# A change to a kernel

A Trainium2 kernel in Tile for eight cores. Each change is traced through the code before it is run; then its result is given, and at the end why.

## The inputs

From the reference program:

~~~python
kernel_name = 'mk_vit_tower_cls_d1_tok_img768_r4_6610c6'
~~~

The reference program's inputs, by name, type and shape, before any split over the cores:

~~~text
x: bfloat16 [128, 224, 224, 3]
cls_tok: bfloat16 [1, 1, 192]
L0_tok_gamma: bfloat16 [3840]
L0_tok_beta: bfloat16 [3840]
L0_tok_W: bfloat16 [3840, 192]
L0_tok_b: bfloat16 [192]
L0_attn_w_in: bfloat16 [192, 768]
L0_attn_b_in: bfloat16 [768]
L0_attn_w_filt: bfloat16 [64, 192]
L0_attn_b_filt: bfloat16 [192]
L0_attn_w_short: bfloat16 [192, 1, 3]
L0_attn_b_short: bfloat16 [192]
L0_attn_w_out: bfloat16 [192, 192]
L0_attn_b_out: bfloat16 [192]
L0_ffn_weights_in: bfloat16 [21, 192]
L0_ffn_weights_out: bfloat16 [21, 192]
~~~

## The kernel

This version passes the check below.

~~~python
import numpy as np
import ml_dtypes
import concourse.bass as bass
import concourse.tile as tile
from concourse import mybir
from concourse.libnrt import PhysicalAddress
from concourse.replica_groups import get_dma_mask_from_physical, logical_to_physical_core_id
BF = mybir.dt.bfloat16
HF = mybir.dt.float16
F32 = mybir.dt.float32
ACT = mybir.ActivationFunctionType
ALU = mybir.AluOpType
AX = mybir.AxisListType
NB = 16
CH = 8
NT = 112
D = 192
H = 96
F = 3840
RW = 680
KT = 8
SP = 200
NJ = 25
TL = 99
PW = 296
GC = 32
NG = D // GC
EPS_TOK = 1e-3
EPS_LN = 1e-5
def input_shard_spec():
    return {"x": (("core_a", "core_b", "hbm"), None, None, None)}
def _consts():
    bf = ml_dtypes.bfloat16
    ident = np.eye(128, dtype=np.float32).astype(bf)
    sel = np.zeros((120, 2, 162), np.float32)
    cnt = np.zeros((18, 54), np.float32)
    for j in range(16):
        for s in range(5):
            for c in range(3):
                row = (j * 5 + s) * 3 + c
                dj = {1: -1, 2: 1}.get(s, 0)
                di = {3: -1, 4: 1}.get(s, 0)
                sel[row // 2, row % 2, (di + 1) * 54 + 3 * (j + dj + 1) + c] = 1.0
                for i in range(16):
                    cnt[i + di + 1, 3 * (j + dj + 1) + c] += 1.0
    sel = sel.astype(bf).reshape(120, 324)
    cn = np.zeros((1024,), np.float32)
    cn[:972] = cnt.reshape(-1)
    cn = np.ascontiguousarray(cn.reshape(8, 128).T)
    basis = np.zeros((65, 394), np.float32)
    ff = np.arange(64, dtype=np.float32)
    for k in range(197):
        basis[:64, 295 - k] = np.sin((np.float32(k) * ff / np.float32(64)).astype(np.float32))
        basis[64, 295 - k] = 1.0
    mask = np.zeros((112, 2), np.float32)
    for p in range(112):
        mask[p, 0] = 0.0 if p % 14 == 0 else 1.0
        mask[p, 1] = 0.0 if p % 14 == 13 else 1.0
    return ident, sel, cn, basis, mask
def kernel(tc, ins, outs):
    nc = tc.nc
    out = outs[0]
    x = ins["x"]
    ident_np, sel_np, cn_np, basis_np, mask_np = _consts()
    c_ident = nc.inline_tensor(ident_np, name="c_ident")
    c_sel = nc.inline_tensor(sel_np, name="c_sel")
    c_cn = nc.inline_tensor(cn_np, name="c_cn")
    c_basis = nc.inline_tensor(basis_np, name="c_basis")
    c_mask = nc.inline_tensor(mask_np, name="c_mask")
    rd = nc.dram_tensor("rd_filt", [D, 394], HF)
    from contextlib import ExitStack
    with ExitStack() as es:
        cst = es.enter_context(tc.tile_pool(name="cst", bufs=1))
        work = es.enter_context(tc.tile_pool(name="work", bufs=2))
        small = es.enter_context(tc.tile_pool(name="small", bufs=4))
        psum = es.enter_context(tc.tile_pool(name="psum", bufs=2, space=bass.MemoryType.PSUM))
        def pt():
            return psum.tile([128, 1024], BF, name="pt")
        def pm():
            return psum.tile([128, 512], F32, name="pm")
        def p2():
            return psum.tile([128, 1024], BF, name="p2")
        def p2h():
            return psum.tile([128, 1024], HF, name="p2")
        def pt_f():
            return psum.tile([128, 512], F32, name="pt")
        def p2_f():
            return psum.tile([128, 512], F32, name="p2")
        def pa():
            return psum.tile([128, 512], F32, name="pa")
        late = es.enter_context(tc.tile_pool(name="late", bufs=1))
        ph1 = tc.tile_pool(name="ph1", bufs=1)
        xpool = ph1.__enter__()
        px0 = tc.tile_pool(name="px0", bufs=1, side="right")
        x0pool = px0.__enter__()
        early = tc.tile_pool(name="early", bufs=1)
        epool = early.__enter__()
        gb_raw = epool.tile([16, 2, 240], BF, name="gb_raw")
        nc.scalar.dma_start(out=gb_raw[:, 0, :], in_=ins["L0_tok_gamma"][:].rearrange("(t p) -> t p", p=240))
        nc.scalar.dma_start(out=gb_raw[:, 1, :], in_=ins["L0_tok_beta"][:].rearrange("(t p) -> t p", p=240))
        sel = epool.tile([120, 2, 162], BF, name="sel")
        nc.scalar.dma_start(out=sel[:].rearrange("p a b -> p (a b)"), in_=c_sel[:, :])
        ident = cst.tile([128, 128], BF, name="ident")
        nc.sync.dma_start(out=ident[:], in_=c_ident[:, :])
        wraw = epool.tile([120, 16, 2, D], BF, name="wraw")
        wsrc = ins["L0_tok_W"][:, :].rearrange("(t p u) e -> p t (u e)", p=120, u=2)
        for q in range(2):
            eng = nc.sync if q == 0 else nc.scalar
            eng.dma_start(out=wraw[:, q * 8:(q + 1) * 8, :, :].rearrange("p t u e -> p t (u e)"), in_=wsrc[:, q * 8:(q + 1) * 8, :])
        mask = cst.tile([112, 2], F32, name="mask")
        nc.scalar.dma_start(out=mask[:], in_=c_mask[:, :])
        cn = cst.tile([128, KT], F32, name="cn")
        nc.scalar.dma_start(out=cn[:], in_=c_cn[:, :])
        brow = epool.tile([1, D], BF, name="brow")
        nc.scalar.dma_start(out=brow[:], in_=ins["L0_tok_b"][:].unsqueeze(0))
        xt = []
        for c in range(2):
            t = (x0pool if c == 0 else xpool).tile([NT, 18, RW], BF, name="x%d" % c)
            eng = nc.vector if c == 0 else nc.gpsimd
            eng.memset(t[:, 0, :].bitcast(F32), 0.0)
            eng.memset(t[:, 17, :].bitcast(F32), 0.0)
            eng.memset(t[:, 1:17, 0:4].bitcast(F32), 0.0)
            eng.memset(t[:, 1:17, 674:680].bitcast(F32), 0.0)
            xt.append(t)
        for c in range(2):
            t = xt[c]
            src = x[c * CH:(c + 1) * CH, :, :, :].rearrange("b (h r) w c -> (b h) r (w c)", r=16)
            nc.sync.dma_start(out=t[1:NT, 0, 3:675], in_=src[0:NT - 1, 15, :])
            nc.sync.dma_start(out=t[0:NT - 1, 17, 3:675], in_=src[1:NT, 0, :])
            for q in range(2):
                nc.sync.dma_start(out=t[:, 1 + 8 * q:9 + 8 * q, 3:675], in_=src[:, 8 * q:8 * q + 8, :])
        def mask_halo(c):
            t = xt[c]
            nc.vector.tensor_scalar(out=t[:, 0, 3:675], in0=t[:, 0, 3:675], scalar1=mask[:, 0:1], scalar2=None, op0=ALU.mult)
            nc.vector.tensor_scalar(out=t[:, 17, 3:675], in0=t[:, 17, 3:675], scalar1=mask[:, 1:2], scalar2=None, op0=ALU.mult)
        selg = epool.tile([120, 16, 2, 420], BF, name="selg")
        sgf = selg[:].rearrange("p t u m -> p (t u) m")
        nc.gpsimd.memset(sgf[:, :, 0:128].bitcast(F32), 0.0)
        nc.gpsimd.memset(sgf[:, :, 290:420].bitcast(F32), 0.0)
        epst = cst.tile([128, 2], F32, name="epst")
        nc.vector.memset(epst[:, 0:1], EPS_TOK)
        nc.vector.memset(epst[:, 1:2], EPS_LN)
        warm = late.tile([128, 2], F32, name="warm")
        nc.scalar.activation(out=warm[:], in_=epst[:], func=ACT.Sqrt)
        one1 = late.tile([1, 128], BF, name="one1")
        nc.vector.memset(one1[:], 1.0)
        ones = epool.tile([128, 128], HF, name="ones")
        nc.vector.memset(ones[:], 1.0)
        wf_b = epool.tile([65, D], BF, name="wf_b")
        nc.gpsimd.dma_start(out=wf_b[0:64, :], in_=ins["L0_attn_w_filt"][:, :])
        nc.gpsimd.dma_start(out=wf_b[64:65, :], in_=ins["L0_attn_b_filt"][:].unsqueeze(0))
        basis = epool.tile([65, 394], F32, name="basis")
        nc.gpsimd.dma_start(out=basis[:], in_=c_basis[:, :])
        gbp = p2()
        for q in range(2):
            for u in range(2):
                nc.tensor.transpose(gbp[0:120, (2 * q + u) * 16:(2 * q + u + 1) * 16], in_=gb_raw[:, q, u:240:2], identity=ident[0:16, 0:16])
        gf = epool.tile([120, 2, 16], F32, name="gf")
        nc.vector.tensor_copy(out=gf[:].rearrange("p u t -> p (u t)"), in_=gbp[0:120, 0:32])
        bet = epool.tile([120, 2, 16], BF, name="bet")
        nc.scalar.copy(out=bet[:].rearrange("p u t -> p (u t)"), in_=gbp[0:120, 32:64])
        for t in range(16):
            for u in range(2):
                dst = selg[:, t, u, 128:290]
                if t % 2 == 0 or u == 0:
                    nc.vector.tensor_scalar(out=dst, in0=sel[:, u, :], scalar1=gf[:, u, t:t + 1], scalar2=None, op0=ALU.mult)
                else:
                    nc.scalar.activation(out=dst, in_=sel[:, u, :], func=ACT.Copy, scale=gf[:, u, t:t + 1])
        identh = cst.tile([128, 128], HF, name="identh")
        nc.vector.tensor_copy(out=identh[:], in_=ident[:])
        cnf = epool.tile([128, KT], F32, name="cnf")
        nc.vector.tensor_scalar(out=cnf[:], in0=cn[:], scalar1=-1.0 / F, scalar2=None, op0=ALU.mult)
        cnb = cst.tile([128, KT], BF, name="cnb")
        nc.vector.tensor_copy(out=cnb[:], in_=cn[:])
        wc = cst.tile([128, KT, D + 1], HF, name="wc")
        nc.vector.tensor_copy(out=wc[:, :, D], in_=cn[:])
        for k in range(KT):
            pw = pm() if k % 2 == 0 else pa()
            terms = []
            for t in range(16):
                off = 128 * k - 54 * t
                if -128 < off < 162:
                    terms += [(t, 0, 128 + off), (t, 1, 128 + off)]
            for n, (t, u, off) in enumerate(terms):
                nc.tensor.matmul(pw[:, 0:D], lhsT=selg[:, t, u, off:off + 128], rhs=wraw[:, t, u, :], start=(n == 0), stop=(n == len(terms) - 1))
            nc.scalar.copy(out=wc[:, k, 0:D], in_=pw[:, 0:D])
        pS = pm()
        for k in range(KT):
            nc.tensor.matmul(pS[:, 0:D], lhsT=ones[:], rhs=wc[:, k, 0:D], start=(k == 0), stop=(k == KT - 1))
        for k in range(KT):
            nc.vector.scalar_tensor_tensor(out=wc[:, k, 0:D], in0=pS[:, 0:D], scalar=cnf[:, k:k + 1], in1=wc[:, k, 0:D], op0=ALU.mult, op1=ALU.add)
        wf = epool.tile([65, D], F32, name="wf")
        nc.vector.tensor_copy(out=wf[:], in_=wf_b[:])
        c_bc = cst.tile([128, D], F32, name="c_bc")
        def bias_row():
            pC = pa()
            for t in range(16):
                for u in range(2):
                    nc.tensor.matmul(pC[:, 0:D], lhsT=bet[:, u, t:t + 1].to_broadcast([120, 128]), rhs=wraw[:, t, u, :], start=(t + u == 0), stop=False)
            nc.tensor.matmul(pC[:, 0:D], lhsT=one1[:], rhs=brow[:], start=False, stop=True)
            nc.scalar.copy(out=c_bc[:], in_=pC[:, 0:D])
        def filter_table():
            rsb = epool.tile([H, 2, 394], HF, name="rsb")
            for h in range(2):
                ps = pa()
                nc.tensor.matmul(ps[0:H, 0:394], lhsT=wf[:, h * H:(h + 1) * H], rhs=basis[:], start=True, stop=True)
                nc.scalar.copy(out=rsb[:, h, :], in_=ps[0:H, 0:394])
            nc.gpsimd.dma_start(out=rd[:, :].rearrange("(h p) u -> p h u", p=H), in_=rsb[:])
        def load_group(g, pool=None):
            t = (pool or tpool).tile([TL, GC * PW + 32], HF, name="tpan")
            nc.gpsimd.memset(t[:, GC * PW:], 0.0)
            src = bass.AP(rd, g * GC * 394, [[1, TL], [394, GC], [1, PW]])
            nc.sync.dma_start(out=t[:, 0:GC * PW].rearrange("p (d m) -> p d m", m=PW), in_=src)
            return t
        w_in = cst.tile([97, 2, 768], BF, name="w_in")
        nc.gpsimd.dma_start(out=w_in[0:96, :, :], in_=ins["L0_attn_w_in"][:, :].rearrange("(h p) e -> p h e", p=H))
        nc.gpsimd.dma_start(out=w_in[96:97, 1, :], in_=ins["L0_attn_b_in"][:].unsqueeze(0))
        w_out = cst.tile([97, 2, D], BF, name="w_out")
        nc.gpsimd.dma_start(out=w_out[0:96, :, :], in_=ins["L0_attn_w_out"][:, :].rearrange("(h p) e -> p h e", p=H))
        wsh_b = late.tile([96, 2, 3], BF, name="wsh_b")
        nc.gpsimd.dma_start(out=wsh_b[:], in_=ins["L0_attn_w_short"][:, :, :].rearrange("(h p) o k -> p h (o k)", p=H))
        bsh = late.tile([96, 2, 1], BF, name="bsh")
        nc.gpsimd.dma_start(out=bsh[:, :, 0], in_=ins["L0_attn_b_short"][:].rearrange("(h p) -> p h", p=H), allow_slow_non_contiguous=True)
        nc.gpsimd.dma_start(out=w_out[96:97, 1, :], in_=ins["L0_attn_b_out"][:].unsqueeze(0))
        wi_raw = late.tile([21, D], BF, name="wi_raw")
        nc.gpsimd.dma_start(out=wi_raw[:], in_=ins["L0_ffn_weights_in"][:, :])
        wo4 = cst.tile([128, 4, D], BF, name="wo4")
        nc.gpsimd.memset(wo4[:], 0.0)
        for j in range(4):
            nc.gpsimd.dma_start(out=wo4[32 * j:32 * j + 21, j, :], in_=ins["L0_ffn_weights_out"][:, :])
        cls_b = late.tile([NB, D], BF, name="cls_b")
        nc.gpsimd.dma_start(out=cls_b[:], in_=ins["cls_tok"][0, :, :].broadcast_to([NB, D]))
        wsh = cst.tile([96, 2, 3], F32, name="wsh")
        bshf = cst.tile([96, 2, 1], F32, name="bshf")
        wiT = cst.tile([96, 2, 21], BF, name="wiT")
        def late_weights():
            nc.vector.tensor_copy(out=wsh[:], in_=wsh_b[:])
            nc.vector.tensor_copy(out=bshf[:], in_=bsh[:])
            pst = p2()
            for h in range(2):
                nc.tensor.transpose(pst[0:H, h * 32:h * 32 + 21], in_=wi_raw[:, h * H:(h + 1) * H], identity=ident[0:21, 0:21])
            nc.scalar.copy(out=wiT[:], in_=pst[0:H, 0:64].rearrange("p (h n) -> p h n", n=32)[:, :, 0:21])
        hd = nc.dram_tensor("hd_res", [NB, SP, D], F32)
        XC = 2 + NB * SP + 32
        xnT = cst.tile([97, 2, XC], HF, name="xnT")
        nc.gpsimd.memset(xnT[:, :, 0:1], 0.0)
        nc.gpsimd.memset(xnT[:, :, 1 + NB * SP:], 0.0)
        xv = [xnT[:, h, 1:1 + NB * SP].rearrange("p (b t) -> p b t", t=SP) for h in range(2)]
        for h in range(2):
            nc.gpsimd.memset(xv[h][:, :, 197:200], 0.0)
        xrT = cst.tile([97, 2, NB * 2 * TL + 32], HF, name="xrT")
        nc.gpsimd.memset(xrT[:, :, NB * 2 * TL:], 0.0)
        xrv = [xrT[:, h, 0:NB * 2 * TL].rearrange("p (b i t) -> p b i t", i=2, t=TL) for h in range(2)]
        def ones_row(k):
            if k == 0:
                nc.gpsimd.memset(xnT[96:97, 1, :], 1.0)
            else:
                nc.gpsimd.memset(xrT[96:97, 1, :], 1.0)
                nc.gpsimd.memset(xrv[1][96:97, :, 1, 0:1], 0.0)
        def layernorm(dst, src, np_, eps):
            st = small.tile([128, 6], F32, name="st")
            nc.vector.bn_stats(out=st[0:np_, :], in_=src)
            ag = small.tile([128, 2], F32, name="ag")
            nc.vector.bn_aggr(out=ag[0:np_, :], in_=st[0:np_, :])
            sd = small.tile([128, 1], F32, name="sd")
            nc.scalar.activation(out=sd[0:np_, :], in_=ag[0:np_, 1:2], func=ACT.Sqrt, bias=eps)
            rs = small.tile([128, 1], F32, name="rs")
            nc.vector.reciprocal(out=rs[0:np_, :], in_=sd[0:np_, :])
            nc.gpsimd.tensor_scalar(out=dst, in0=src, scalar1=ag[0:np_, 0:1], scalar2=rs[0:np_, :], op0=ALU.subtract, op1=ALU.mult)
        xc_cls = late.tile([NB, D], HF, name="xc_cls")
        def cls_rows():
            hc = late.tile([NB, 2, D], F32, name="hc")
            nc.vector.memset(hc[:], 0.0)
            nc.vector.tensor_copy(out=hc[:, 0, :], in_=cls_b[:])
            nc.gpsimd.dma_start(out=hd[:, 0, :], in_=hc[:, 0, :])
            nc.gpsimd.dma_start(out=hd[:, 197:200, :], in_=hc[:, 1:2, :].to_broadcast([NB, 3, D]))
            layernorm(xc_cls[:], hc[:, 0, :], NB, epst[0:NB, 1:2])
        def cls_cols():
            pst = p2h()
            for h in range(2):
                nc.tensor.transpose(pst[0:H, h * 16:(h + 1) * 16], in_=xc_cls[:, h * H:(h + 1) * H], identity=identh[0:NB, 0:NB])
                nc.scalar.copy(out=xv[h][0:96, :, 0], in_=pst[0:H, h * 16:(h + 1) * 16])
        panels = []
        x2 = []
        for n in range(4):
            t = xpool.tile([NT, 1024], BF, name="x2_%d" % n)
            nc.gpsimd.memset(t[:, 972:1024], 0.0)
            x2.append(t)
        h0c = [xpool.tile([NT, 14, D], F32, name="h0_%d" % c) for c in range(2)]
        NPAIR = 14
        xTs, sqs = [], []
        for n in range(4):
            for lst, nm in ((xTs, "xT"), (sqs, "sq")):
                t = xpool.tile([128, KT * NT + 16], BF, name="%s%d" % (nm, n))
                nc.gpsimd.memset(t[:, KT * NT:], 0.0)
                lst.append(t)
        st8 = [dict() for _ in range(NPAIR)]
        def compact(s):
            c, w0 = divmod(s * 2, 14)
            for u in range(2):
                ww = w0 + u
                xb = x2[(2 * s + u) % 4]
                ceng = nc.vector if s <= 2 or u == 0 else nc.gpsimd
                ceng.tensor_copy(out=xb[:, 0:972].rearrange("p (r q) -> p r q", q=54), in_=xt[c][:, :, ww * 48:ww * 48 + 54])
        def trans(s, u):
            xb = x2[(2 * s + u) % 4]
            ptile = pt()
            for k in range(KT):
                nc.tensor.transpose(ptile[:, k * NT:(k + 1) * NT], in_=xb[:, k * 128:(k + 1) * 128], identity=ident[0:NT, 0:NT])
            xT, sq = xTs[(2 * s + u) % 4], sqs[(2 * s + u) % 4]
            nc.vector.tensor_copy(out=xT[:, 0:KT * NT], in_=ptile[:, 0:KT * NT])
            nc.scalar.activation(out=sq[:, 0:KT * NT], in_=ptile[:, 0:KT * NT], func=ACT.Square)
            st8[s].setdefault("xT", []).append((xT, sq))
        def mms(s):
            ps = pm() if s % 2 == 0 else pa()
            st8[s]["ps"] = ps
            for u in range(2):
                xT, sq = st8[s]["xT"][u]
                o = u * 200
                for k in range(KT):
                    nc.tensor.matmul(ps[:, o:o + D + 1], lhsT=xT[:, k * NT:k * NT + 128], rhs=wc[:, k, :], start=(k == 0), stop=(k == KT - 1))
                for k in range(KT):
                    nc.tensor.matmul(ps[:, o + 194:o + 195], lhsT=sq[:, k * NT:k * NT + 128], rhs=cnb[:, k:k + 1], start=(k == 0), stop=(k == KT - 1))
        def post_m2(s):
            pv = st8[s]["ps"][0:NT, 0:400].rearrange("p (u e) -> p u e", u=2)
            m2 = small.tile([NT, 2, 1], F32, name="m2")
            nc.scalar.activation(out=m2[:], in_=pv[:, :, D:D + 1], func=ACT.Square, scale=1.0 / F)
            vv = small.tile([NT, 2, 1], F32, name="vv")
            nc.vector.scalar_tensor_tensor(out=vv[:], in0=pv[:, :, 194:195], scalar=1.0 / F, in1=m2[:], op0=ALU.mult, op1=ALU.subtract)
            st8[s]["vv"] = vv
        def post_sd(s):
            sd = small.tile([NT, 2], F32, name="sdt")
            nc.scalar.activation(out=sd[:], in_=st8[s]["vv"][:, :, 0], func=ACT.Sqrt, bias=epst[0:NT, 0:1])
            st8[s]["sd"] = sd
        def post_h0(s):
            c, w0 = divmod(s * 2, 14)
            ps = st8[s]["ps"]
            rs = small.tile([NT, 2], F32, name="rst")
            nc.vector.reciprocal(out=rs[:], in_=st8[s]["sd"][:])
            ag = small.tile([NT, 2, 2], F32, name="agt")
            bs = small.tile([NT, 2, 6], F32, name="bst")
            for u in range(2):
                nc.vector.scalar_tensor_tensor(out=h0c[c][:, w0 + u, :], in0=ps[0:NT, u * 200:u * 200 + D], scalar=rs[:, u:u + 1], in1=c_bc[0:NT, :], op0=ALU.mult, op1=ALU.add)
            for u in range(2):
                nc.vector.bn_stats(out=bs[:, u, :], in_=h0c[c][:, w0 + u, :])
            for u in range(2):
                nc.vector.bn_aggr(out=ag[:, u, :], in_=bs[:, u, :])
            st8[s]["ag"] = ag
        def post_sl(s):
            sl = small.tile([NT, 2], F32, name="slt")
            nc.scalar.activation(out=sl[:], in_=st8[s]["ag"][:, :, 1], func=ACT.Sqrt, bias=epst[0:NT, 1:2])
            st8[s]["sl"] = sl
        def post_xn(s):
            c, w0 = divmod(s * 2, 14)
            rl = small.tile([NT, 2], F32, name="rlt")
            nc.vector.reciprocal(out=rl[:], in_=st8[s]["sl"][:])
            ag = st8[s]["ag"]
            xn = work.tile([NT, 2, D], HF, name="xn", bufs=4)
            for u in range(2):
                nc.gpsimd.tensor_scalar(out=xn[:, u, :], in0=h0c[c][:, w0 + u, :], scalar1=ag[:, u, 0:1], scalar2=rl[:, u:u + 1], op0=ALU.subtract, op1=ALU.mult)
            st8[s]["xn"] = xn
        def fintr(s):
            xn = st8[s]["xn"]
            p2t = p2h()
            for h in range(2):
                for u in range(2):
                    nc.tensor.transpose(p2t[0:H, (2 * h + u) * NT:(2 * h + u + 1) * NT], in_=xn[:, u, h * H:(h + 1) * H], identity=identh[0:NT, 0:NT])
            st8[s]["p2t"] = p2t
        def finev(s):
            c, w0 = divmod(s * 2, 14)
            p2t = st8[s]["p2t"]
            for h in range(2):
                dst = xv[h][0:96, c * CH:(c + 1) * CH, 1:197].rearrange("p b (r w) -> p b r w", w=14)
                for u in range(2):
                    nc.scalar.copy(out=dst[:, :, :, w0 + u], in_=p2t[0:H, (2 * h + u) * NT:(2 * h + u + 1) * NT].rearrange("p (b r) -> p b r", r=14))
            st8[s].clear()
        def finish_chunk(c):
            for h in range(2):
                for i in range(2):
                    src = xv[h][0:96, c * CH:(c + 1) * CH, i * TL:(i + 1) * TL]
                    nc.gpsimd.tensor_copy(out=xrv[h][0:96, c * CH:(c + 1) * CH, i, ::-1], in_=src)
            nc.sync.dma_start(out=hd[c * CH:(c + 1) * CH, 1:197, :].rearrange("b (r w) e -> b r (w e)", w=14), in_=h0c[c][:].rearrange("p w e -> p (w e)"))
        def gates(b):
            A = pa()
            for i in range(2):
                for h in range(2):
                    rows = 96 + h
                    o = (2 * b + i) * TL
                    nc.tensor.matmul(A[:, i * 256:i * 256 + D], lhsT=xrT[0:rows, h, o:o + 128], rhs=w_in[0:rows, h, 0:D], start=(h == 0), stop=(h == 1))
            nc.scalar.copy(out=xp[:, :, :, b], in_=A[0:TL, :].rearrange("p (i e) -> p i e", i=2)[:, :, 0:D])
            zp = [pt_f(), pm(), p2_f()]
            for i in range(2):
                for n in range(3):
                    for h in range(2):
                        rows = 96 + h
                        o = 1 + b * SP + i * TL
                        nc.tensor.matmul(zp[n][:, i * 256:i * 256 + D], lhsT=xnT[0:rows, h, o:o + 128], rhs=w_in[0:rows, h, (n + 1) * D:(n + 2) * D], start=(h == 0), stop=(h == 1))
            zv = [t[0:TL, :].rearrange("p (i e) -> p i e", i=2)[:, :, 0:D] for t in zp]
            sz = work.tile([TL, 2, D], HF, name="sz")
            nc.scalar.activation(out=sz[:], in_=zv[0], func=ACT.Silu)
            t1 = work.tile([TL, 2, D], HF, name="t1")
            nc.vector.tensor_tensor(out=t1[:], in0=zv[1], in1=sz[:], op=ALU.mult)
            nc.vector.tensor_tensor(out=G[:, :, b, :], in0=zv[2], in1=t1[:], op=ALU.mult)
        ET = mybir.EngineType
        order_cm = tc.manual_schedule(engines={ET.PE, ET.Activation, ET.DVE, ET.Pool})
        order_cm.__enter__()
        mask_halo(0)
        compact(0)
        trans(0, 0)
        trans(0, 1)
        compact(1)
        for s in range(NPAIR + 4):
            a1, a2, a4 = 0 <= s - 1 < NPAIR, 0 <= s - 2 < NPAIR, 0 <= s - 4 < NPAIR
            if s == 2:
                filter_table()
            if s == 4:
                early.__exit__(None, None, None)
                mask_halo(1)
            if s == 5:
                cls_rows()
            if s == 7:
                late_weights()
                cls_cols()
            if s in (6, 8):
                ones_row(s // 8)
            if s == 8:
                px0.__exit__(None, None, None)
                seqA_cm = tc.tile_pool(name="seqA", bufs=1, side="right", reuse_waits="tile")
                seqA = seqA_cm.__enter__()
                xp = seqA.tile([TL, 2, D, NB], HF, name="xp")
                G = seqA.tile([TL, 2, NB, D], HF, name="G")
                tcm = tc.tile_pool(name="tpool", bufs=3, side="right", reuse_waits="tile")
                tpool = tcm.__enter__()
            if s in (8, 9, 10):
                panels.append(load_group(len(panels)))
            if s + 2 < NPAIR:
                compact(s + 2)
            if a2:
                post_xn(s - 2)
            if a1:
                post_m2(s - 1)
            if s + 1 < NPAIR:
                trans(s + 1, 0)
            if a1:
                post_sd(s - 1)
            if s + 1 < NPAIR:
                trans(s + 1, 1)
            if a4:
                fintr(s - 4)
            if a1:
                post_h0(s - 1)
            if s < NPAIR:
                mms(s)
            if s == 0:
                bias_row()
            if a4:
                finev(s - 4)
            if a1:
                post_sl(s - 1)
            if s >= 15:
                gates(2 * s - 30)
                gates(2 * s - 29)
            if s - 4 == 6:
                finish_chunk(0)
            if s - 4 == 13:
                finish_chunk(1)
        ph1.__exit__(None, None, None)
        seq = es.enter_context(tc.tile_pool(name="seq", bufs=1, reuse_waits="tile"))
        Cs = []
        for n in range(2):
            C = seq.tile([128, 8, 32], BF, name="fC%d" % n)
            nc.gpsimd.memset(C[:], 0.0)
            Cs.append(C)
        seq2_cm = tc.tile_pool(name="seq2", bufs=1, reuse_waits="tile")
        seq2 = seq2_cm.__enter__()
        tcm2 = tc.tile_pool(name="tpool2", bufs=2, side="right", reuse_waits="tile")
        tpool2 = tcm2.__enter__()
        panels.append(load_group(3, tpool2))
        panels.append(load_group(4, tpool2))
        yT = seq.tile([97, 2, NB, SP], BF, name="yT")
        yf = [yT[:, h, :, :].rearrange("p b t -> p (b t)") for h in range(2)]
        def short_conv(h, q):
            n = 4 * SP
            c0 = q * n
            dst = yf[h][0:96, c0:c0 + n]
            tb = seq.tile([96, 2, n], HF, name="tb", bufs=2)
            nc.vector.tensor_scalar(out=dst, in0=xnT[0:96, h, c0:c0 + n], scalar1=wsh[:, h, 0:1], scalar2=None, op0=ALU.mult)
            nc.vector.tensor_scalar(out=tb[:, 0, :], in0=xnT[0:96, h, c0 + 1:c0 + 1 + n], scalar1=wsh[:, h, 1:2], scalar2=bshf[:, h, :], op0=ALU.mult, op1=ALU.add)
            nc.vector.tensor_scalar(out=tb[:, 1, :], in0=xnT[0:96, h, c0 + 2:c0 + 2 + n], scalar1=wsh[:, h, 2:3], scalar2=None, op0=ALU.mult)
            nc.gpsimd.tensor_tensor(out=tb[:, 0, :], in0=tb[:, 0, :], in1=tb[:, 1, :], op=ALU.add)
            nc.gpsimd.tensor_tensor(out=dst, in0=dst, in1=tb[:, 0, :], op=ALU.add)
        for b in range(6, NB):
            gates(b)
            if b % 2 == 0:
                short_conv(*divmod((b - 6) // 2, 4))
        order_cm.__exit__(None, None, None)
        yp = seq2.tile([TL, 2 * NB * D + 32], BF, name="y")
        nc.gpsimd.memset(yp[:, 2 * NB * D:], 0.0)
        nc.gpsimd.memset(yT[96:97, 1, :, :], 1.0)
        y = yp[:, 0:2 * NB * D].rearrange("p (i b d) -> p i b d", i=2, b=NB)
        def y_cols(h):
            for q in range(4):
                p = pt()
                pv = p[:, 0:800].rearrange("p (b i t) -> p b i t", b=4, i=2)
                for bb in range(4):
                    for i in range(2):
                        o = (i * NB + 4 * q + bb) * D + h * H
                        w = H if h == 0 else 128
                        nc.tensor.transpose(pv[0:w, bb, i, 0:TL], in_=yp[:, o:o + w], identity=ident[0:TL, 0:TL])
                dst = yT[0:96, h, 4 * q:4 * q + 4, 0:198].rearrange("p b (i t) -> p b i t", i=2)
                nc.vector.tensor_tensor(out=dst, in0=pv[0:96, :, :, 0:TL], in1=dst, op=ALU.add)
        for g in range(NG):
            if g == 5:
                y_cols(0)
            if g >= 5:
                panels.append(load_group(g))
            P = panels[g]
            for e in range(2):
                if g in (1, 2) and 5 + 2 * (g - 1) + e < 8:
                    short_conv(1, 1 + 2 * (g - 1) + e)
                cp = pm() if e == 0 else pa()
                for dd in range(GC // 2):
                    d = g * GC + e * (GC // 2) + dd
                    m0 = (e * (GC // 2) + dd) * PW + 99
                    o = dd * 2 * NB
                    nc.tensor.matmul(cp[:, o:o + 2 * NB], lhsT=P[:, m0:m0 + 128], rhs=xp[:, :, d, :], start=True, stop=False)
                    nc.tensor.matmul(cp[:, o:o + NB], lhsT=P[:, m0 - TL:m0 - TL + 128], rhs=xp[:, 1, d, :], start=False, stop=False)
                    nc.tensor.matmul(cp[:, o + NB:o + 2 * NB], lhsT=P[:, m0 + TL:m0 + TL + 128], rhs=xp[:, 0, d, :], start=False, stop=True)
                c0 = g * GC + e * (GC // 2)
                cv = cp[0:TL, :].rearrange("p (d i b) -> p i d b", i=2, b=NB)
                for i in range(2):
                    nc.vector.tensor_tensor(
                        out=y[:, i, :, c0:c0 + GC // 2].rearrange("p b d -> p d b"),
                        in0=cv[:, i, :, :],
                        in1=G[:, i, :, c0:c0 + GC // 2].rearrange("p b d -> p d b"), op=ALU.mult)
        y_cols(1)
        tcm2.__exit__(None, None, None)
        tcm.__exit__(None, None, None)
        seqA_cm.__exit__(None, None, None)
        fin = es.enter_context(tc.tile_pool(name="fin", bufs=1, side="right", reuse_waits="tile"))
        hs = fin.tile([128, NJ, D], F32, name="hs")
        hdv = hd[:, :, :].rearrange("b (q j) e -> (b q) j e", j=NJ)
        for j0, j1 in ((19, 25), (0, 6), (6, 12), (12, 19)):
            nc.sync.dma_start(out=hs[:, j0:j1, :], in_=hdv[:, j0:j1, :])
        SPAN = 127 * NJ + 1
        def out_proj(ps, j):
            for h in range(2):
                nc.tensor.matmul(ps, lhsT=yf[h][0:96 + h, j:j + SPAN:NJ], rhs=w_out[0:96 + h, h, :], start=(h == 0), stop=(h == 1))
        def s0(j, m, pool):
            ps = pm()
            for u in range(m):
                out_proj(ps[:, u * 256:u * 256 + D], j + u)
            hv = hs[:, j:j + m, :]
            nc.vector.tensor_tensor(out=hv, in0=ps[:, :].rearrange("p (u e) -> p u e", u=2)[:, 0:m, 0:D], in1=hv, op=ALU.add)
            ag = small.tile([128, 2, 2], F32, name="ag3")
            for u in range(m):
                bs = small.tile([128, 6], F32, name="bs3")
                nc.vector.bn_stats(out=bs[:], in_=hs[:, j + u, :])
                nc.vector.bn_aggr(out=ag[:, u, :], in_=bs[:])
            sl = small.tile([128, 2], F32, name="sl3")
            nc.scalar.activation(out=sl[:, 0:m], in_=ag[:, 0:m, 1], func=ACT.Sqrt, bias=epst[:, 1:2])
            rl = small.tile([128, 2], F32, name="rl3")
            nc.vector.reciprocal(out=rl[:, 0:m], in_=sl[:, 0:m])
            nm = small.tile([128, 2], F32, name="nm3")
            nc.vector.scalar_tensor_tensor(out=nm[:, 0:m], in0=ag[:, 0:m, 0], scalar=-1.0, in1=rl[:, 0:m], op0=ALU.mult, op1=ALU.mult)
            xc = work.tile([128, 2, D], HF, name="xc", bufs=3)
            for u in range(m):
                if u == 1 and pool:
                    nc.gpsimd.tensor_scalar(out=xc[:, 1, :], in0=hs[:, j + 1, :], scalar1=ag[:, 1, 0:1], scalar2=rl[:, 1:2], op0=ALU.subtract, op1=ALU.mult)
                else:
                    nc.scalar.activation(out=xc[:, u, :], in_=hs[:, j + u, :], func=ACT.Identity, scale=rl[:, u:u + 1], bias=nm[:, u:u + 1])
            return xc
        def s1(xc, m, pl):
            p2t = p2h()
            for u in range(m):
                for h in range(2):
                    nc.tensor.transpose(p2t[0:H, (2 * u + h) * 128:(2 * u + h + 1) * 128], in_=xc[:, u, h * H:(h + 1) * H], identity=identh[:])
            xcT = work.tile([96, 4, 128], HF, name="xcT", bufs=3)
            nc.scalar.copy(out=xcT[:, 0:2 * m, :].rearrange("p a t -> p (a t)"), in_=p2t[0:H, 0:256 * m])
            for u in range(m):
                for h in range(2):
                    nc.tensor.matmul(pl[:, u, :], lhsT=xcT[:, 2 * u + h, :], rhs=wiT[:, h, :], start=(h == 0), stop=(h == 1))
        def fff(C, pl, n):
            V = nc.vector
            A = work.tile([128, 8, 21], F32, name="fA")[:, 0:n]
            g = work.tile([128, 8, 21], F32, name="fg")[:, 0:n]
            M = work.tile([128, 8, 21], F32, name="fM")[:, 0:n]
            T = work.tile([128, 8, 11], F32, name="fT")[:, 0:n]
            S = work.tile([128, 8, 1], F32, name="fS")[:, 0:n]
            Cv = C[:, 0:n, :]
            nc.scalar.activation(out=A, in_=pl, func=ACT.Gelu)
            V.tensor_scalar(out=g, in0=pl, scalar1=0.0, scalar2=None, op0=ALU.is_gt)
            V.tensor_copy(out=M[:, :, 2:3], in_=g[:, :, 0:1])
            V.tensor_scalar(out=M[:, :, 1:2], in0=g[:, :, 0:1], scalar1=-1.0, scalar2=1.0, op0=ALU.mult, op1=ALU.add)
            for lo, hi in ((1, 3), (3, 7), (7, 10)):
                kids = M[:, :, 2 * lo + 1:2 * hi + 1].rearrange("p n (i c) -> p n i c", c=2)
                V.tensor_tensor(out=kids[:, :, :, 1], in0=M[:, :, lo:hi], in1=g[:, :, lo:hi], op=ALU.mult)
                V.tensor_tensor(out=kids[:, :, :, 0], in0=M[:, :, lo:hi], in1=kids[:, :, :, 1], op=ALU.subtract)
            C1 = work.tile([128, 8, 20], F32, name="fC1")[:, 0:n]
            c4 = C1.rearrange("p n (i c) -> p n i c", c=2)
            m4 = M[:, :, 1:21].rearrange("p n (i c) -> p n i c", c=2)
            for ch in range(2):
                V.tensor_tensor(out=c4[:, :, :, ch], in0=m4[:, :, :, ch], in1=A[:, :, 0:10], op=ALU.mult)
            V.tensor_tensor(out=T[:, :, 0:5], in0=A[:, :, 10:15], in1=A[:, :, 20:21].to_broadcast([128, n, 5]), op=ALU.add)
            V.tensor_tensor(out=T[:, :, 0:5], in0=T[:, :, 0:5], in1=M[:, :, 10:15], op=ALU.mult)
            V.tensor_tensor(out=T[:, :, 5:11], in0=A[:, :, 15:21], in1=M[:, :, 15:21], op=ALU.mult)
            V.tensor_reduce(out=S, in_=T, axis=AX.X, op=ALU.add)
            V.scalar_tensor_tensor(out=S, in0=A[:, :, 20:21], scalar=5.0, in1=S, op0=ALU.mult, op1=ALU.add)
            V.tensor_copy(out=Cv[:, :, 1:20], in_=C1[:, :, 0:19])
            V.tensor_tensor(out=Cv[:, :, 20:21], in0=C1[:, :, 19:20], in1=S, op=ALU.add)
        groups = [list(range(8))]
        seq2_cm.__exit__(None, None, None)
        JG = ((21, 4), (0, 4), (4, 6), (10, 6), (16, 5))
        gat = es.enter_context(tc.tile_pool(name="gat", bufs=1, side="right", reuse_waits="tile"))
        ogs = [gat.tile([128, 8, n * D], BF, name="og%d" % g) for g, (_, n) in enumerate(JG)]
        cc = es.enter_context(tc.collective(replica_groups=groups, shared_outs=[t[:] for t in ogs], sems=len(JG)))
        def store(r, src, j0, n):
            dst = out[r * NB:(r + 1) * NB, :, :]
            dv = bass.AP(dst.tensor, dst.offset + j0 * D, [[197 * D, NB], [NJ * D, 8], [1, n * D]])
            nc.sync.dma_start(out=dv, in_=src)
        def send(gi, j0, n, ob):
            og = ogs[gi]
            sem = cc.sems[gi]
            m = max(0, min(n, 22 - j0))
            for arm in tc.SwitchCoreId([mybir.EngineType.Pool, mybir.EngineType.SP], n=128):
                me = arm.logical % 8
                base = arm.logical - me
                phys = [logical_to_physical_core_id(base + r) for r in range(8)]
                to = PhysicalAddress.from_phys(phys[0])
                masks = [get_dma_mask_from_physical(p, phys[0]) for p in phys]
                if me != 0:
                    cc.remote_dma(og[:, me, :], ob[:, 0:n, :].rearrange("p w e -> p (w e)"), remote_sem=sem, pid=to.pnc, routing_id=to.rid, dma_engine_mask=masks[me])
                    continue
                if gi == 0:
                    cc.wait_entry_barrier(synchronizes=[og[:]])
                store(0, ob[:, 0:m, :].rearrange("p w e -> p (w e)"), j0, m)
                cc.wait_inc(sem, sum(bin(k).count("1") for k in masks[1:]), acquire=[og[:]])
                for r in range(1, 8):
                    store(r, og[:, r, 0:m * D], j0, m)
                if m < n:
                    for q in range(7):
                        t0 = q * NJ + j0 + m
                        nc.gpsimd.dma_start(out=out[0:NB, t0:t0 + n - m, :].rearrange("b t e -> b (t e)"), in_=ob[q:128:8, m:n, :].rearrange("p w e -> p (w e)"))
                        nc.gpsimd.dma_start(out=out[NB:, t0:t0 + n - m, :].rearrange("(r b) t e -> b r (t e)", b=NB), in_=og[q:128:8, 1:8, m * D:n * D])
        def finish_group(gi, j0, n, plv):
            C = Cs[gi % 2]
            fff(C, plv, n)
            ob = gat.tile([128, 6, D], BF, name="ob", bufs=5)
            for q in range((n + 3) // 4):
                p2t = p2()
                nc.tensor.transpose(p2t[:, 0:128], in_=C[:, 4 * q:4 * q + 4, :].rearrange("p n c -> p (n c)"), identity=ident[:])
                cT = work.tile([128, 128], BF, name="cT")
                nc.scalar.copy(out=cT[:], in_=p2t[:, 0:128])
                for r in range(0, min(4, n - 4 * q), 2):
                    m = min(2, n - 4 * q - r)
                    jj = 4 * q + r
                    ps = pt_f()
                    for u in range(m):
                        nc.tensor.matmul(ps[:, u * 256:u * 256 + D], lhsT=cT[:], rhs=wo4[:, r + u, :], start=True, stop=True)
                    nc.vector.tensor_tensor(out=ob[:, jj:jj + m, :], in0=ps[:, :].rearrange("p (u e) -> p u e", u=2)[:, 0:m, 0:D], in1=hs[:, j0 + jj:j0 + jj + m, :], op=ALU.add)
            sends.append((gi, j0, n, ob))
        pend = None
        prev = None
        sends = []
        for gi, (j0, n) in enumerate(JG):
            pl = pa()
            plv = pl[:, 0:n * 24].rearrange("p (n e) -> p n e", e=24)[:, :, 0:21]
            for k, jj in enumerate(range(0, n, 2)):
                m = min(2, n - jj)
                xc = s0(j0 + jj, m, gi < 3)
                if prev is not None:
                    s1(*prev)
                prev = (xc, m, plv[:, jj:jj + m, :])
                if gi == 1 and k == 1:
                    finish_group(*pend)
                    pend = None
            if gi > 1:
                s1(*prev)
                prev = None
            if pend is not None:
                finish_group(*pend)
            pend = (gi, j0, n, plv)
        finish_group(*pend)
        for a in sends:
            send(*a)
~~~

## The check

Each version is built for the chip and then run in the instruction-level simulator with its race detector on. The run must end, and the outputs must be finite and agree with the reference within bounds. A version can fail by a data race, a semaphore race, a deadlock, NaN or inf, wrong values, a read of memory that it has not written, or a refusal by the build. The simulator fills memory that was never written with NaN and refuses most reads of bytes that still belong to an earlier tile. Tile gives a tile its slot at its first write; tiles of one tag take their slots in the order in which the code first writes them, while other ready work may be reordered; a deadlock over slots is found when the kernel is built. The race detector takes semaphore waits and drains, with what follows from them, as order. Queue order serves between TensorE's matmuls and transposes, except in the row-tile case below; on another engine it does not order a compute instruction's write after an earlier compute instruction's read, whatever the distance. It also counts as data races, when nothing orders them, two engines on one PSUM bank and 32-partition quadrant, reads included; two matmuls from different row tiles of one tiling mode into one bank and quadrant; and two Pool instructions in which different Q7 cores both read or both write the same 16 partitions, the cores being counted from each operand's start partition. A wait on an engine's compute instruction covers its earlier compute instructions. Most reads of SBUF or PSUM bytes last written under another tensor's name are refused, padding included.

## Change 1, to the kernel above

~~~diff
--- before.py
+++ after.py
@@ -546,29 +546,33 @@
         def out_proj(ps, j):
             for h in range(2):
                 nc.tensor.matmul(ps, lhsT=yf[h][0:96 + h, j:j + SPAN:NJ], rhs=w_out[0:96 + h, h, :], start=(h == 0), stop=(h == 1))
-        def s0(j, m, pool):
+        def s0(j, m, ag):
             ps = pm()
             for u in range(m):
                 out_proj(ps[:, u * 256:u * 256 + D], j + u)
             hv = hs[:, j:j + m, :]
             nc.vector.tensor_tensor(out=hv, in0=ps[:, :].rearrange("p (u e) -> p u e", u=2)[:, 0:m, 0:D], in1=hv, op=ALU.add)
-            ag = small.tile([128, 2, 2], F32, name="ag3")
             for u in range(m):
                 bs = small.tile([128, 6], F32, name="bs3")
                 nc.vector.bn_stats(out=bs[:], in_=hs[:, j + u, :])
                 nc.vector.bn_aggr(out=ag[:, u, :], in_=bs[:])
-            sl = small.tile([128, 2], F32, name="sl3")
-            nc.scalar.activation(out=sl[:, 0:m], in_=ag[:, 0:m, 1], func=ACT.Sqrt, bias=epst[:, 1:2])
-            rl = small.tile([128, 2], F32, name="rl3")
-            nc.vector.reciprocal(out=rl[:, 0:m], in_=sl[:, 0:m])
+        def rsd(rl, ag, m, pool):
+            if pool:
+                nc.gpsimd.tensor_scalar(out=rl, in0=ag[:, 0:m, 1], scalar1=EPS_LN, scalar2=-0.5, op0=ALU.add, op1=ALU.pow)
+            else:
+                sl = small.tile([128, 6], F32, name="sl3")
+                nc.scalar.activation(out=sl[:, 0:m], in_=ag[:, 0:m, 1], func=ACT.Sqrt, bias=epst[:, 1:2])
+                nc.vector.reciprocal(out=rl, in_=sl[:, 0:m])
+        def norm(j, m, ag, rl, pool):
+            xc = work.tile([128, 2, D], HF, name="xc", bufs=3)
+            n = 1 if pool else m
             nm = small.tile([128, 2], F32, name="nm3")
-            nc.vector.scalar_tensor_tensor(out=nm[:, 0:m], in0=ag[:, 0:m, 0], scalar=-1.0, in1=rl[:, 0:m], op0=ALU.mult, op1=ALU.mult)
-            xc = work.tile([128, 2, D], HF, name="xc", bufs=3)
+            nc.vector.scalar_tensor_tensor(out=nm[:, 0:n], in0=ag[:, 0:n, 0], scalar=-1.0, in1=rl[:, 0:n], op0=ALU.mult, op1=ALU.mult)
             for u in range(m):
-                if u == 1 and pool:
-                    nc.gpsimd.tensor_scalar(out=xc[:, 1, :], in0=hs[:, j + 1, :], scalar1=ag[:, 1, 0:1], scalar2=rl[:, 1:2], op0=ALU.subtract, op1=ALU.mult)
+                if u < n:
+                    nc.scalar.activation(out=xc[:, u, :], in_=hs[:, j + u, :], func=ACT.Identity, scale=rl[:, u:u + 1], bias=nm[:, u:u + 1])
                 else:
-                    nc.scalar.activation(out=xc[:, u, :], in_=hs[:, j + u, :], func=ACT.Identity, scale=rl[:, u:u + 1], bias=nm[:, u:u + 1])
+                    nc.gpsimd.tensor_scalar(out=xc[:, u, :], in0=hs[:, j + u, :], scalar1=ag[:, u, 0:1], scalar2=rl[:, u:u + 1], op0=ALU.subtract, op1=ALU.mult)
             return xc
         def s1(xc, m, pl):
             p2t = p2h()
@@ -665,9 +669,19 @@
         for gi, (j0, n) in enumerate(JG):
             pl = pa()
             plv = pl[:, 0:n * 24].rearrange("p (n e) -> p n e", e=24)[:, :, 0:21]
+            pool = gi < 3
+            ag = small.tile([128, 6, 2], F32, name="ag3")
+            rl = small.tile([128, 6], F32, name="rl3")
+            if not pool:
+                for jj in range(0, n, 2):
+                    s0(j0 + jj, min(2, n - jj), ag[:, jj:, :])
+                rsd(rl[:, 0:n], ag, n, False)
             for k, jj in enumerate(range(0, n, 2)):
                 m = min(2, n - jj)
-                xc = s0(j0 + jj, m, gi < 3)
+                if pool:
+                    s0(j0 + jj, m, ag[:, jj:, :])
+                    rsd(rl[:, jj:jj + m], ag[:, jj:, :], m, True)
+                xc = norm(j0 + jj, m, ag[:, jj:, :], rl[:, jj:], pool)
                 if prev is not None:
                     s1(*prev)
                 prev = (xc, m, plv[:, jj:jj + m, :])
~~~

### Trace

1. Hunks in order.
 - `s0` loses its own `ag3` tile and takes `ag` from the caller. It now ends after `bn_aggr`.
 - New `rsd` writes `rl`, either on Pool (add, then `pow`) or by ACT Sqrt through a `[128, 6]` `sl3` tile plus a DVE reciprocal.
 - New `norm` allocates `xc` (3 bufs) and `nm3`, and writes columns `0:n` of `nm`, with n = 1 when `pool`.
 - The loop allocates per group `ag3` `[128, 6, 2]` and `rl3` `[128, 6]`. Groups 3 and 4 run every `s0` and one `rsd` before any `norm`; groups 0 to 2 run `s0`, `rsd`, `norm` per pair.

2. Shapes and indices. JG sizes are 4, 4, 6, 6, 5, so the largest index in `ag` and `rl` is 5, inside six columns.
 - Group 0, jj = 0: `ag[:, 0:, :]`, m = 2, aggregates at columns 0 and 1. jj = 2: the view starts at column 2, and `ag[:, u, :]` lands on 2 and 3.
 - Group 2, jj = 4: the view holds two columns and m = 2, an exact fit.
 - Group 4: jj = 0, 2, 4 with m = 2, 2, 1. Column 4 is written last, and `rsd(rl[:, 0:n], ag, n, False)` reads 0:5.
 - In `rsd`, `out=rl` is [128, m] against `ag[:, 0:m, 1]`, also [128, m]. In `norm`, `rl[:, jj:]` and `ag[:, jj:, :]` share the offset, so scale and mean belong to row `j + u`.

3. Is any unwritten byte read? In group 0 columns 4 and 5 of `ag` and `rl` are never written.
 - The Pool `rsd` reads only `0:m` of its view, just filled by `s0`. `norm` reads `nm` only for `u < n`, and the `scalar_tensor_tensor` fills `0:n`.
 - With `pool`, u = 1 goes to Pool, which uses `ag[:, 1, 0:1]` and `rl[:, 1:2]`, both written.
 - Without it n = m, so all `nm` columns used are written. `sl[:, 0:m]` is filled over the whole range that reciprocal reads. No stale column is reached.

4. Values. bn_aggr gives mean at index 0 and variance at index 1. `pow(var + EPS_LN, -0.5)` equals the earlier reciprocal of `Sqrt(var + eps)`. Variance plus 1e-5 is positive, so no NaN arises from the power. `nm` is still -mean·rl, and Identity with scale `rl` and bias `nm` gives (h − mean)·rl; Pool's subtract then mult gives the same. The two routes agree up to rounding.

5. Is the new Pool instruction legal? It has one SBUF fp32 input, an SBUF fp32 output and two immediates; PSUM is not touched, which matters because the Trainium skill's PSUM page bars GPSIMD from PSUM. The form is the `tensor_scalar` that Pool already runs, with `op1=ALU.pow` new. The Trainium skill does not say which ALU ops Pool accepts. No printed line refuses `pow`, so this stays as a residual risk rather than a finding.

6. Order around Pool's `rl`. DVE writes `ag`, Pool reads it, Pool writes `rl`; then DVE reads `rl[:, 0:1]` for `nm`, ACT reads it as scale, and Pool reads `rl[:, 1:2]`.
 - These are named tile accesses, so Tile emits the cross-engine waits from its access history.
 - Pool's own write of `rl` then read of it: the Trainium skill's GPSIMD page warns that consecutive Pool instructions are not a barrier between cores. Here every operand starts at partition 0, so core k reads the 16 partitions core k wrote, and Tile also tracks the read-after-write.
 - Removed waits: the ACT Sqrt and DVE reciprocal leave the pooled path. Their wait on `ag` is taken over by the Pool read of `ag`, and the wait on `rl` by its new readers.
 - `hs[:, j + u, :]` is read by `norm` after `s0` wrote it. In groups 3 and 4 more `s0` calls lie between, on other `hs` columns, so the same dependency holds.

7. Slots.
 - `pm`: group 3 makes three `s0` tiles in a row with 2 bufs. Each is released by the DVE add in its own `s0`, which depends only on the matmuls and `hs`; the third takes the first's slot without waiting on any `norm`.
 - `ag3` and `rl3` have 4 bufs for 5 groups. Group 4 takes group 0's slots, whose last readers are group 0's `norm` calls, far earlier in the code.
 - `bs3` dies at each `bn_aggr`. `sl3` is written only twice.
 - `xc` has 3 bufs, and `prev` holds one while the next is written: at group 1, k = 0 the group 0 tail and the new tile are live, two in all. Groups 3 and 4 start with `prev` None because `gi > 1` flushed it.
 - `pa`: group 2's `pl` is first written by `s1` at its k = 1; group 0's `pl` was consumed by `finish_group` at group 1, k = 1. No cycle appears.

8. Space, rounding each tile to 32 bytes per partition. `ag3` goes from 32 to 64 bytes in 4 bufs, so growth is 128; `rl3` and `sl3` stay at 32 (24 bytes used). The tight moment is with `seq2` and `tpool2` open.
 - `cst`: 35808, mainly `xnT` 12960, `xrT` 12800, `wc` 3104, `w_in` 3072.
 - `work`: 18112. `late`: 3040. `small`: 17 tags, 15 at 32 and 2 at 64, times 4 = 2432.
 - `seq`: 1024 + 12800 + 6400 = 20224. `seq2`: 12352. Left side: 91968.
 - Right side: `xp` and `G` 24576, five panels of 19008 = 95040; 119616.
 - Sum 211584, against about 208 KiB. It leaves about 1,200 bytes.
 - The earlier peak with `ph1` (68768) and three panels: 59392 + 68768 + 81600 = 209760. It fits too.

9. PSUM. `pm`, `pa`, `p2`, `pt` keep two banks each, eight in all. Bank access by PE and DVE in `s0` is within one tile and is serialised by Tile; moving later `s0` calls forward changes only when slots turn over.

10. Weighing. No race, stale read, slot cycle or overflow came out of the traced lines. The riskiest new access is the Pool `pow` writing `rl[:, jj:jj + m]`, read at once by three engines; it is closed by its sole writer `nc.gpsimd.tensor_scalar(out=rl, ...)` on a tracked tile, at matching offsets. What remains is a possible build refusal of `pow` on Pool, which nothing printed supports. The forecast is that the version passes.

Verdict before the run: it passes the check (chance of passing: 85 in 100).

### Result

The version was refused by the build.

~~~text
AssertionError: tensor_scalar on nc.gpsimd: op0=add and op1=pow must each be one of bypass, add, subtract, mult, max, min, is_equal, is_gt, is_ge, is_le, is_lt, the Pool engine's TENSOR_SCALAR op set (neuron-cc: NCC_IXCG966 "Instruction engine check failed (Pool)"; a bit-vector op pair is a Vector-engine-only form there, NCC_IBIR766). not_equal and the bit-vector ops run on nc.vector.tensor_scalar; divide, pow, mod and abs_max on neither engine's tensor_scalar
~~~

## Trying a fix

The message refuses `tensor_scalar on nc.gpsimd` with `op0=add and op1=pow`. Only one printed line has that pair: `nc.gpsimd.tensor_scalar(out=rl, ...)` in `rsd`, added by the change. It is built when `pool` is true, so group 0, with `gi < 3`, meets it at its first pair, after `s0` and before `norm`. `add` is in the listed set and `pow` is not. Step 5 named this possibility but left it as a residual risk. The message also bars `pow` from `nc.vector.tensor_scalar`, so changing the engine is no cure. A repair has to supply 1/sqrt(var + EPS_LN) by legal instructions. The other arm of `rsd` already does so, with the eps in `epst[:, 1:2]`; using it everywhere keeps the split into `s0`, `rsd` and `norm`, the batching of groups 3 and 4, and Pool's share of `norm`. The other printed Pool `tensor_scalar` lines use `subtract` and `mult`, both in the set.

~~~diff
--- before.py
+++ after.py
@@ -557,11 +557,8 @@
                 nc.vector.bn_stats(out=bs[:], in_=hs[:, j + u, :])
                 nc.vector.bn_aggr(out=ag[:, u, :], in_=bs[:])
-        def rsd(rl, ag, m, pool):
-            if pool:
-                nc.gpsimd.tensor_scalar(out=rl, in0=ag[:, 0:m, 1], scalar1=EPS_LN, scalar2=-0.5, op0=ALU.add, op1=ALU.pow)
-            else:
-                sl = small.tile([128, 6], F32, name="sl3")
-                nc.scalar.activation(out=sl[:, 0:m], in_=ag[:, 0:m, 1], func=ACT.Sqrt, bias=epst[:, 1:2])
-                nc.vector.reciprocal(out=rl, in_=sl[:, 0:m])
+        def rsd(rl, ag, m):
+            sl = small.tile([128, 6], F32, name="sl3")
+            nc.scalar.activation(out=sl[:, 0:m], in_=ag[:, 0:m, 1], func=ACT.Sqrt, bias=epst[:, 1:2])
+            nc.vector.reciprocal(out=rl, in_=sl[:, 0:m])
         def norm(j, m, ag, rl, pool):
             xc = work.tile([128, 2, D], HF, name="xc", bufs=3)
@@ -676,10 +673,10 @@
                 for jj in range(0, n, 2):
                     s0(j0 + jj, min(2, n - jj), ag[:, jj:, :])
-                rsd(rl[:, 0:n], ag, n, False)
+                rsd(rl[:, 0:n], ag, n)
             for k, jj in enumerate(range(0, n, 2)):
                 m = min(2, n - jj)
                 if pool:
                     s0(j0 + jj, m, ag[:, jj:, :])
-                    rsd(rl[:, jj:jj + m], ag[:, jj:, :], m, True)
+                    rsd(rl[:, jj:jj + m], ag[:, jj:, :], m)
                 xc = norm(j0 + jj, m, ag[:, jj:, :], rl[:, jj:], pool)
                 if prev is not None:
~~~

No `pow` is left, and the Sqrt and reciprocal pair is the one that the passing kernel ran. `sl3` is now written nine times instead of twice, but each tile is freed by the reciprocal right after it, so four slots suffice. Its size and tag existed already, so no byte is added and about 1,200 stay free by the trace's total. The remaining risk is a fault in the reordered `s0` calls or the shared `ag3` and `rl3` tiles that the refusal hid; none shows in the lines. Chance of passing: 90 in 100.

The patched version passed the check.

The run confirms that the build takes the patched version and that its outputs pass; the patched version was not run on a chip. The patch cures the fault. It gives up the part of the change that took the root on Pool: groups 0 to 2 again use ACT Sqrt and a DVE reciprocal for each pair. The code shows another place: those groups could also batch `rsd` per group, which no run tested.

## Why change 1 failed

The rule that decides the case comes from the message: the Pool engine's `tensor_scalar` accepts a fixed op set, and both ops of the instruction must be in it. A legal operand layout does not make up for an op outside the set. Before the change these lines were protected because Pool was given only the subtract and mult of the normalisation, while the root and the reciprocal ran on ACT and DVE.

On a chip. The build refuses this version, so no program exists and nothing reaches a chip.

The trace in hindsight. Step 5 reached the right line and weighed it wrongly, keeping the refusal only as "a residual risk rather than a finding". It wrote that the form "is the `tensor_scalar` that Pool already runs, with `op1=ALU.pow` new" and that "No printed line refuses `pow`". It let a known form stand in for an op that it saw was new, and it let the lack of a printed prohibition count towards passing. Step 10 named the `pow` line as the riskiest access and closed that access by tile tracking, which says nothing about the op; it then named a build refusal of `pow` as what remains, set it aside as something "which nothing printed supports", and forecast a pass.

The printed code gave a warning: the Pool `tensor_scalar` calls already there use only `subtract` with `mult`, and `pow` occurs nowhere else. That was a reason for a lower chance, not proof of a refusal; the exact rule comes from the message.

The sum in step 8, the values in step 4 and the slot order in step 7 do not bear on the refusal. The patched version keeps the tile sizes and the order of the `s0` and `norm` calls, and it passed.

To carry over. When a change gives a Pool `tensor_scalar` an ALU op that no instruction of that form in the kernel uses, check the op itself against the set which that engine and instruction form accept; `pow` belongs to neither engine's `tensor_scalar`.
